# A change to a kernel

A Trainium2 kernel in raw Bass. Each change is traced through the code before it is run; then its result is given, and at the end why.

## The inputs

From the reference program:

~~~python
kernel_name = 'mk_adj_ffn_d2_adj_r2_5e0f9f'
~~~

The reference program's inputs, by name, type and shape:

~~~text
x: float32 [16, 512, 128]
adj: float32 [512, 512]
L0_gnn_W: float32 [128, 128]
L0_gnn_a: float32 [256, 1]
L0_ffn_W_in: float32 [128, 644]
L0_ffn_conv_w: float32 [384, 4]
L0_ffn_conv_b: float32 [384]
L0_ffn_dt_bias: float32 [4]
L0_ffn_A_log: float32 [4]
L0_ffn_D: float32 [4]
L0_ffn_norm_w: float32 [256]
L0_ffn_W_out: float32 [256, 128]
L0_ffn_W_lin: float32 [128, 128]
L0_ffn_b_lin: float32 [128]
L1_gnn_alpha_train: float32 [512]
L1_gnn_w: float32 [128, 128]
L1_gnn_d: float32 [128]
L1_gnn_fc_in_w: float32 [128, 128]
L1_gnn_fc_in_b: float32 [128]
L1_ffn_Wr: float32 [128, 8]
L1_ffn_br: float32 [8]
L1_ffn_W1: float32 [8, 128, 128]
L1_ffn_b1: float32 [8, 128]
L1_ffn_g1: float32 [8, 128]
L1_ffn_be1: float32 [8, 128]
L1_ffn_m1: float32 [8, 128]
L1_ffn_v1: float32 [8, 128]
L1_ffn_W2: float32 [8, 128, 128]
L1_ffn_b2: float32 [8, 128]
L1_ffn_g2: float32 [8, 128]
L1_ffn_be2: float32 [8, 128]
L1_ffn_m2: float32 [8, 128]
L1_ffn_v2: float32 [8, 128]
L1_ffn_Wo: float32 [8, 128, 128]
L1_ffn_bo: float32 [8, 128]
~~~

## The kernel

This version passes the check below. Parts that the changes do not touch are left out, as marked.

~~~python
from contextlib import ExitStack
from math import comb
import concourse.bass as bass
from concourse import mybir
F32 = mybir.dt.float32
F32R = mybir.dt.float32r
ALU = mybir.AluOpType
ACT = mybir.ActivationFunctionType
P = 128
B, N, D = 16, 512, 128
T = N // P
Q = B * T
# ... lines 13 to 18 left out
EXPERTS = 8
# ... lines 20 to 24 left out
def wait_apart(eng, sem, value, seen):
    wait(eng, sem, value)
    eng.sem_inc(seen, 1)
# ... lines 28 to 70 left out
class Halves:
    def __init__(self, mem, name, *shape):
        self.high = mem.sb(name + "_high", *shape, dt=F32R)
        self.low = mem.sb(name + "_low", *shape, dt=F32R)
        self.seen = self.high[tuple(slice(None) for _ in shape)].bitcast(F32)
    def at(self, *index):
        return self.high[(slice(None), *index)], self.low[(slice(None), *index)]
# ... lines 78 to 102 left out
def setup(nc, m, IN):
    with ExitStack() as stack:
        mem = Memory(nc, stack)
        S = mem.sem
# ... lines 107 to 136 left out
        with nc.Block() as block:
            @block.sync
            def _(sp):
# ... lines 140 to 144 left out
                for dst, name, form in ((m.W1, "L1_ffn_W1", "e d h -> d e h"), (m.W2, "L1_ffn_W2", "e d h -> d e h"),
                                        (m.W3, "L1_ffn_Wo", "e d h -> d e h")):
# ... lines 147 to 149 left out
            def _(pool):
# ... lines 151 to 164 left out
                for k, at in enumerate((32, 72)):
# ... lines 166 to 174 left out
            def _(act):
# ... lines 176 to 185 left out
                for k, name in enumerate(("b1", "g1", "be1", "m1", "v1", "b2", "g2", "be2", "m2", "v2")):
# ... lines 187 to 195 left out
                def keep_power(k, dst, ts):
                    for t in ts:
                        act.wait_ge(S("L_product"), T * k + t + 1)
                        act.activation(dst[:, t, :], bank[4 + t][:, :], ACT.Copy).then_inc(S("L_copied"), 1)
# ... lines 200 to 202 left out
                act.activation(WT[:, :], bank[0][:, 0:256], ACT.Copy).then_inc(S("turned_copied"), 1)
                act.wait_ge(S("turned"), 2)
                act.activation(WOT[:, :], bank[1][:, 0:256], ACT.Copy).then_inc(S("turned_copied"), 1)
# ... lines 206 to 209 left out
                act.activation(BT[:, :], bank[0][:, 256:336], ACT.Copy).then_inc(S("bn_turned_copied"), 1)
                act.wait_ge(S("fc_b_products"), 1)
                act.activation(m.CR[:, :], bank[1][0:3, 0:384], ACT.Copy)
# ... lines 213 to 276 left out
            def _(dve):
# ... lines 278 to 322 left out
                for k, (at, n) in enumerate(((2, 1), (3, 2), (5, 4))):
# ... lines 324 to 337 left out
                last = [0] * 9
                for k in range(9):
                    done += 1
                    last[k] = done
                    dve.tensor_scalar(m.E[:, k, :], FRP[:, STEPS - k, :], float(comb(STEPS, k)), None,
                                      ALU.mult).then_inc(S("E_terms"), 1)
                for r in range(STEPS):
                    for k in range(STEPS - r):
                        dve.wait_ge(S("E_terms"), last[k])
                        done += 1
                        last[k] = done
# ... lines 349 to 351 left out
                for k in range(2):
# ... lines 353 to 355 left out
                    dve.tensor_tensor(c, bb, mm_, ALU.subtract).then_inc(S("bn"), 1)
# ... lines 357 to 361 left out
def attention(nc, m):
    with ExitStack() as stack:
        mem = Memory(nc, stack)
        S = mem.sem
# ... lines 366 to 381 left out
        with nc.Block() as block:
            @block.gpsimd
            def _(pool):
                over_batches(pool, lambda b, u, first, last: make_rstd(pool, m, S("stats1_kept"), b))
            @block.vector
            def _(dve):
                def norm(b, u):
                    wait(dve, S("h_turned"), b - 1)
                    for t in range(T):
                        q = b * T + t
                        dve.tensor_scalar(H[u][:, t, :], m.X[:, bass.ds(q * P, P)], m.MV[:, bass.ds(q, 1), 0],
                                          m.RSTD[:, bass.ds(q, 1)], ALU.subtract, ALU.mult).then_inc(S("h_ready"), 1)
# ... lines 394 to 400 left out
                def columns(b, u):
                    s1 = WH[u][:, :, 128]
                    dve.wait_ge(S("masked"), b * T + T)
                    dve.wait_ge(S("wh_ready"), b + 1)
                    dve.tensor_tensor(C[u][:, 1, :], s1, C[u][:, 0, :], ALU.add).then_inc(S("cols"), 1)
                    dve.wait_ge(S("cols"), b * 4 + 1)
                    dve.scalar_tensor_tensor(out=C[u][:, 2, :], in0=C[u][:, 1, :], scalar=LEAK, in1=C[u][:, 1, :],
                                             op0=ALU.mult, op1=ALU.max).then_inc(S("cols"), 1)
                    dve.wait_ge(S("cols"), b * 4 + 2)
                    dve.tensor_tensor(C[u][:, 3, :], s1, C[u][:, 2, :], ALU.subtract).then_inc(S("cols"), 1)
                    dve.scalar_tensor_tensor(out=C[u][:, 4, :], in0=s1, scalar=LEAK, in1=C[u][:, 2, :],
                                             op0=ALU.mult, op1=ALU.subtract).then_inc(S("cols"), 1)
                def score(b, u, t):
                    if t == 0:
                        dve.wait_ge(S("cols"), b * 4 + 4)
                    dve.wait_ge(S("leaky_made"), b * T + t + 1)
                    dve.scalar_tensor_tensor(out=ZM[u][:, t, :], in0=ZM[u][:, t, :], scalar=C[u][:, 3, t:t + 1],
                                             in1=V2[:, t, :], op0=ALU.add, op1=ALU.max).then_inc(S("scored"), 1)
                def update(b, u):
                    dve.wait_ge(S("exped"), b * T + T)
                    dve.reciprocal(RC[:, :], C[u][:, 5, :]).then_inc(S("recip"), 1)
                    dve.wait_ge(S("recip"), b + 1)
                    for t in range(T):
                        dve.wait_ge(S("mixed"), b * T + T)
                        xt = m.X[:, bass.ds((b * T + t) * P, P)]
                        dve.scalar_tensor_tensor(out=xt, in0=b_o[:, t * P:(t + 1) * P], scalar=RC[:, t:t + 1], in1=xt,
                                                 op0=ALU.mult, op1=ALU.add).then_inc(S("x1"), 1)
                def stats(b):
                    wait_apart(dve, S("x1"), b * T + T, m.waited)
                    wait_apart(dve, S("stats1_known"), b * T, m.waited)
                    for t in range(T):
                        dve.bn_stats(ST[:, t, :], m.X[:, bass.ds((b * T + t) * P, P)]).then_inc(S("stats1"), 1)
                def means(b):
                    wait_apart(dve, S("stats1"), b * T + T, m.waited)
                    wait_apart(dve, S("stats1_kept"), b, m.waited)
                    for t in range(T):
                        dve.bn_aggr(MVS[:, t, :], ST[:, t, :]).then_inc(S("stats1_known"), 1)
                def keep(b):
                    dve.wait_ge(S("stats1_known"), b * T + T)
                    keep_stats(dve, m, MVS, b, S("stats1_kept"))
                norm(0, 0)
                norm(1, 1)
                mask(0, 0, range(T))
                columns(0, 0)
                def body(b, u, first, one_ahead, two_ahead):
                    for t in range(T):
                        score(b, u, t)
                    if not first:
                        update(b - 1, 1 - u)
                    if one_ahead:
                        mask(b + 1, 1 - u, (0, 1))
                    if not first:
                        stats(b - 1)
                    if one_ahead:
                        mask(b + 1, 1 - u, (2, 3))
                    if not first:
                        means(b - 1)
                    if one_ahead:
                        columns(b + 1, 1 - u)
                    if not first:
                        keep(b - 1)
                    if two_ahead:
                        norm(b + 2, u)
                turns(dve, body)
                update(B - 1, 1)
                stats(B - 1)
                means(B - 1)
                keep(B - 1)
            @block.tensor
            def _(pe):
                def transposes(b, u):
                    wait(pe, S("ht_ready"), b)
                    for t in range(T):
                        pe.wait_ge(S("h_ready"), b * T + t + 1)
                        mm = pe.transpose(b_ht[:, t * P:(t + 1) * P], H[u][:, t, :], m.IDENT[:, :])
                    mm.then_inc(S("h_turned"), 1)
                def project(b, u):
                    pe.wait_ge(S("ht_ready"), b + 1)
                    wait(pe, S("masked"), (b - 1) * T)
                    pe.matmul(b_s2[u][:, :], m.WA2B[:, :], HTS[u][:, :], start=True, stop=True).then_inc(S("s2_ready"), 1)
                    wait(pe, S("wh_ready"), b)
                    for t in range(T):
                        at = 130 * (t % 2)
                        mm = pe.matmul(b_wh[t // 2][:, at:at + 130], HTS[u][:, t * P:(t + 1) * P], m.WEXT[:, :],
                                       start=True, stop=True)
                    mm.then_inc(S("wh_product"), 1)
                def turn(b, u, t):
                    pe.wait_ge(S("exped"), b * T + t + 1)
                    wait(pe, S("probs_t"), b * T + t - 1)
                    for s in range(T):
                        mm = pe.transpose(b_pt[t % 2][:, s * P:(s + 1) * P], PS[:, t, s * P:(s + 1) * P], m.IDENT[:, :])
                    mm.then_inc(S("probs_turned"), 1)
                def mix(b, u, t):
                    pe.wait_ge(S("probs_t"), b * T + t + 1)
                    if t == 0:
                        wait(pe, S("x1"), b * T)
                    for s in range(T):
                        mm = pe.matmul(b_o[:, t * P:(t + 1) * P], PT[t % 2][:, s, :], WH[u][:, s, 0:128],
                                       start=(s == 0), stop=(s == T - 1))
                    mm.then_inc(S("mixed"), 1)
                for u in range(2):
                    transposes(u, u)
                    project(u, u)
                def body(b, u, first, one_ahead, two_ahead):
                    turn(b, u, 0)
                    turn(b, u, 1)
                    mix(b, u, 0)
                    turn(b, u, 2)
                    mix(b, u, 1)
                    turn(b, u, 3)
                    mix(b, u, 2)
                    if two_ahead:
                        transposes(b + 2, u)
                    mix(b, u, 3)
                    if two_ahead:
                        project(b + 2, u)
                turns(pe, body)
            @block.scalar
            def _(act):
                def keep_ht(b, u):
                    act.wait_ge(S("h_turned"), b + 1)
                    wait(act, S("wh_product"), b - 1)
                    act.activation(HTS[u][:, :], b_ht[:, :], ACT.Copy).then_inc(S("ht_ready"), 1)
                def keep_wh(b, u):
                    act.wait_ge(S("wh_product"), b + 1)
                    wait(act, S("mixed"), (b - 1) * T)
                    wait(act, S("cols"), (b - 1) * 4)
                    act.activation(WH[u][:, 0:2, :], b_wh[0][:, 0:260].rearrange("p (t n) -> p t n", t=2), ACT.Copy)
                    act.activation(WH[u][:, 2:4, :], b_wh[1][:, 0:260].rearrange("p (t n) -> p t n", t=2), ACT.Copy)\
                       .then_inc(S("wh_ready"), 1)
                def leaky(b, u):
                    act.wait_ge(S("cols"), b * 4 + 4)
                    wait(act, S("scored"), b * T)
                    for t in range(T):
                        act.activation(V2[:, t, :], ZM[u][:, t, :], ACT.Identity, bias=C[u][:, 4, t:t + 1], scale=LEAK)\
                           .then_inc(S("leaky_made"), 1)
                def exp(b, u, t):
                    act.wait_ge(S("scored"), b * T + t + 1)
                    if t == 0:
                        wait(act, S("recip"), b - 1)
                        wait(act, S("probs_turned"), b * T)
                    act.activation(PS[:, t, :], ZM[u][:, t, :], ACT.Exp, accum_out=C[u][:, 5, t:t + 1])\
                       .then_inc(S("exped"), 1)
                def evacuate(b, t):
                    act.wait_ge(S("probs_turned"), b * T + t + 1)
                    wait(act, S("mixed"), b * T + t - 1)
                    act.activation(PT[t % 2][:, :, :], tiles(b_pt[t % 2][:, :]), ACT.Copy).then_inc(S("probs_t"), 1)
                for u in range(2):
                    keep_ht(u, u)
                    keep_wh(u, u)
                leaky(0, 0)
                def body(b, u, first, one_ahead, two_ahead):
                    exp(b, u, 0)
                    exp(b, u, 1)
                    evacuate(b, 0)
                    exp(b, u, 2)
                    evacuate(b, 1)
                    exp(b, u, 3)
                    evacuate(b, 2)
                    evacuate(b, 3)
                    if two_ahead:
                        keep_ht(b + 2, u)
                    if one_ahead:
                        leaky(b + 1, 1 - u)
                    if two_ahead:
                        keep_wh(b + 2, u)
                turns(act, body)
        retire(nc, mem)
def normalise(nc, m, name, extra):
    with ExitStack() as stack:
        mem = Memory(nc, stack)
        S = mem.sem
        H = [mem.sb(f"{name}_h{u}", P, T, P) for u in range(2)]
        HTS = [mem.sb(f"{name}_ht{u}", P, N) for u in range(2)]
        b_ht = mem.banks(f"{name}_b_ht", 2)
        x = extra(nc, m, mem, H, HTS)
        with nc.Block() as block:
            @block.gpsimd
            def _(pool):
                over_batches(pool, lambda *a: x.pool(pool, *a))
            @block.vector
            def _(dve):
                x.dve_start(dve)
                def norm(b, u):
                    wait(dve, S("h_turned"), b - 1)
                    x.wait_h_free(dve, b)
                    for t in range(T):
                        q = b * T + t
                        dve.tensor_scalar(H[u][:, t, :], m.X[:, bass.ds(q * P, P)], m.MV[:, bass.ds(q, 1), 0],
                                          m.RSTD[:, bass.ds(q, 1)], ALU.subtract, ALU.mult).then_inc(S("h_ready"), 1)
                norm(0, 0)
                norm(1, 1)
                def body(b, u, first, one_ahead, two_ahead):
                    if two_ahead:
                        norm(b + 2, u)
                    x.dve(dve, b, u)
                turns(dve, body)
                x.dve_end(dve)
            @block.tensor
            def _(pe):
                def turn(b, u):
                    wait(pe, S("ht_ready"), b - 1)
                    for t in range(T):
                        pe.wait_ge(S("h_ready"), b * T + t + 1)
                        mm = pe.transpose(b_ht[u][:, t * P:(t + 1) * P], H[u][:, t, :], m.IDENT[:, :])
                    mm.then_inc(S("h_turned"), 1)
                def body(b, u, first, last):
                    if not last:
                        turn(b + 1, 1 - u)
# ... lines 610 to 615 left out
            def _(act):
                def body(b, u, first, last):
# ... lines 618 to 620 left out
                    act.activation(HTS[u][:, :], b_ht[u][:, :], ACT.Copy).then_inc(S("ht_ready"), 1)
# ... lines 622 to 624 left out
            def _(sp):
                def body(b, u, first, last):
# ... lines 627 to 632 left out
def mamba_steps(nc, m, mem, H, HTS):
    S = mem.sem
# ... lines 635 to 662 left out
    def dve_end(e):
# ... lines 664 to 667 left out
        e.scalar_tensor_tensor(out=flat(EX[:, :, :]), in0=flat(U[:, :, :]), scalar=1.0, in1=flat(EX[:, :, :]),
                               op0=ALU.subtract, op1=ALU.subtract).then_inc(S("dt_rest"), 1)
# ... lines 670 to 673 left out
        e.tensor_tensor(LN[:, :, :], LN[:, :, :], EX[:, :, :], ALU.subtract).then_inc(S("dt_rest"), 1)
# ... lines 675 to 684 left out
    def pe_end(e):
        e.wait_ge(S("dA_ready"), 1)
        for k, mask in enumerate((m.LE, m.GT, m.ONES)):
            e.matmul(b_sum[k][:, 0:Q * HEADS], mask[:, :], flat(m.DA[:, :, :]), start=True, stop=True)\
             .then_inc(S("dA_sums"), 1)
    def act_end(act):
# ... lines 691 to 696 left out
        for k, dst in enumerate((m.EA, m.DD, m.CD)):
# ... lines 698 to 700 left out
    def pool(e, b, u, first, last):
# ... lines 702 to 708 left out
def mamba(nc, m):
    with ExitStack() as stack:
        mem = Memory(nc, stack)
        S = mem.sem
# ... lines 713 to 743 left out
        def after(b, u, c, chunks=1):
            return (b, u, c + chunks) if c + chunks < T else (b + 1, 1 - u, c + chunks - T)
        def before(b, u, c):
            return (b, u, c - 1) if c else (b - 1, 1 - u, T - 1)
        def slot(u, k):
            return (5 * u + k) % 2
        with nc.Block() as block:
            @block.sync
            def _(sp):
# ... lines 753 to 755 left out
                def body(b, u, first, last):
                    if not last:
# ... lines 758 to 767 left out
            def _(pe):
                def project(b, u, k):
# ... lines 770 to 773 left out
                    elif k == 1:
# ... lines 775 to 833 left out
                def finish(b, u, c):
                    k = c % 2
                    q = T * b + c
                    pe.wait_ge(S("yt_ready"), q + 1)
                    wait(pe, S("x2"), q)
                    pe.wait_ge(S("cb_masked"), min(q + 3, Q) if isinstance(q, int) else q + 3)
                    for g in range(2):
                        mm = pe.matmul(b_o[:, 0:P], YT[k][:, g, :], m.WF[:, g, :], start=(g == 0), stop=(g == 1))
                    mm.then_inc(S("out_product"), 1)
# ... lines 843 to 845 left out
                def body(b, u, first, last):
                    for c in range(T):
                        if c < T - 1:
                            if not last:
                                project(b + 1, 1 - u, c)
                            scores(b, u, c + 1)
                        elif not last:
# ... lines 853 to 855 left out
                        if not (first and c == 0):
                            turn_y(*before(b, u, c))
                        outputs(b, u, c)
                        if not (first and c == 0):
                            finish(*before(b, u, c))
                over_batches(pe, body)
                turn_y(B - 1, 1, T - 1)
                finish(B - 1, 1, T - 1)
            @block.scalar
            def _(act):
# ... lines 866 to 869 left out
                                   scale=m.CW[:, g, 3:4]).then_inc(S("tap_ready"), 1)
                def gate(b, u, k):
                    act.wait_ge(S("z_product"), 2 * b + k + 1)
                    wait(act, S("y_ready"), T * (b - 1))
                    act.activation(ZS[u][:, 2 * k:2 * k + 2, :], b_pj[slot(u, 3 + k)][:, :].rearrange("p (t n) -> p t n", t=2),
                                   ACT.Silu).then_inc(S("z_ready"), 1)
                def silu(b, u, g):
                    act.wait_ge(S("conv_ready"), 3 * b + g + 1)
                    wait(act, S("outputs"), T * (b - 1))
                    act.activation(XC[u][:, g, :], CV[u][:, g, :], ACT.Silu).then_inc(S("xbc_ready"), 1)
                def scores(b, u, c):
                    k = c % 2
                    q = T * b + c
                    act.wait_ge(S("x_turned"), q + 1)
                    wait(act, S("x_scaled"), 3 * (q - 1))
                    wait(act, S("outputs"), q - 1)
                    wait(act, S("state_products"), 3 * b + (c - 1 if c else 0))
                    act.activation(XH[k][:, :], b_x[:, 0:320], ACT.Copy).then_inc(S("xh_ready"), 1)
                    act.wait_ge(S("seg_sums"), q + 1)
                    act.activation(ES[k][:, :, :], b_seg[:, :].rearrange("p (h l) -> p h l", h=HEADS), ACT.Exp)\
                       .then_inc(S("seg_exp"), 1)
                def finish(b, u, c):
                    k = c % 2
                    q = T * b + c
                    act.wait_ge(S("y_ready"), q + 1)
                    wait(act, S("rms_ready"), q - 1)
                    wait(act, S("squared"), q)
                    act.activation(SQ[:, :], Y[k][:, :], ACT.Square, accum_out=RS[k][:, 0:1]).then_inc(S("squared"), 1)
                    act.wait_ge(S("y_turned"), q + 1)
                    wait(act, S("out_product"), q - 1)
                    act.activation(YT[k][:, :, :], b_yt[:, 0:256].rearrange("p (g l) -> p g l", g=2), ACT.Copy)\
                       .then_inc(S("yt_ready"), 1)
                for g in range(3):
                    tap(0, 0, g)
                for k in range(2):
                    gate(0, 0, k)
                for g in range(3):
                    silu(0, 0, g)
                scores(0, 0, 0)
                def body(b, u, first, last):
                    for c in range(T):
                        if c < T - 1:
                            if not last:
                                tap(b + 1, 1 - u, c)
                            scores(b, u, c + 1)
                        elif not last:
                            for g in range(3):
                                silu(b + 1, 1 - u, g)
                            for k in range(2):
                                gate(b + 1, 1 - u, k)
                            scores(b + 1, 1 - u, 0)
                        if c:
                            finish(b, u, c - 1)
                        elif not first:
                            finish(b - 1, 1 - u, T - 1)
                over_batches(act, body)
                finish(B - 1, 1, T - 1)
            @block.gpsimd
            def _(pool):
                def rhs(b, u, c):
                    k = c % 2
                    wait_apart(pool, S("seg_sums"), T * b + c - 1, m.waited)
                    pool.tensor_tensor(SR[k][:, :, :], m.LE[:, :].unsqueeze(1).broadcast_to([P, HEADS, P]),
                                       over_heads(m.DA, b, c, P), ALU.mult).then_inc(S("seg_rhs"), 1)
                def scale(b, u, c):
                    k = c % 2
                    q = T * b + c
                    wait(pool, S("outputs"), q - 1)
                    wait(pool, S("state_products"), 3 * b + (c - 1 if c else 0))
                    wait(pool, S("y_ready"), q - 1)
                    wait_apart(pool, S("xh_ready"), q + 1, m.waited)
                    xh = heads(XH[k][:, 0:INNER])
                    pool.tensor_tensor(heads(XDT[k][:, :]), xh, over_heads(m.DTS, b, c), ALU.mult).then_inc(S("x_scaled"), 1)
                    pool.tensor_tensor(heads(XW[k][:, :]), xh, over_heads(m.DD, b, c), ALU.mult).then_inc(S("x_scaled"), 1)
                    pool.tensor_tensor(heads(XD[k][:, :]), xh, m.DH[:, :].unsqueeze(2).broadcast_to([P, HEADS, HD]),
                                       ALU.mult).then_inc(S("x_scaled"), 1)
                def rms(b, u, c):
                    k = c % 2
                    q = T * b + c
                    pool.wait_ge(S("squared"), q + 1)
                    wait_apart(pool, S("x2"), q - 1, m.waited)
                    pool.tensor_scalar(RS[k][:, 1:2], RS[k][:, 0:1], 1.0 / INNER, LN_EPS, ALU.mult, ALU.add)\
                        .then_inc(S("mean_square"), 1)
                    pool.wait_ge(S("mean_square"), q + 1)
                    pool.tensor_tensor(RS[k][:, 1:2], RS[k][:, 1:2], m.MHALF[:, 0:1], ALU.pow).then_inc(S("rms_ready"), 1)
                rhs(0, 0, 0)
                rhs(0, 0, 1)
                scale(0, 0, 0)
                def body(b, u, first, last):
                    for c in range(T):
                        if not (last and c + 2 >= T):
                            rhs(*after(b, u, c, 2))
                        if not (last and c + 1 >= T):
                            scale(*after(b, u, c))
                        if not (first and c == 0):
                            rms(*before(b, u, c))
                        if c == 0 and two_before(b):
                            make_rstd(pool, m, S("stats_kept"), b - 2)
                over_batches(pool, body)
                rms(B - 1, 1, T - 1)
                make_rstd(pool, m, S("stats_kept"), B - 2)
                make_rstd(pool, m, S("stats_kept"), B - 1)
            @block.vector
            def _(dve):
# ... lines 974 to 1031 left out
                def gate(b, u, c):
                    q = T * b + c
                    y = Y[c % 2][:, :]
                    dve.wait_ge(S("y_summed"), q + 1)
                    if c % 2 == 0:
                        dve.wait_ge(S("z_ready"), 2 * b + c // 2 + 1)
                    dve.tensor_tensor(y, y, ZS[u][:, c, :], ALU.mult).then_inc(S("y_ready"), 1)
                def finish(b, u, c):
                    q = T * b + c
                    dve.wait_ge(S("out_product"), q + 1)
                    dve.wait_ge(S("rms_ready"), q + 1)
                    xq = m.X[:, bass.ds(q * P, P)]
                    dve.scalar_tensor_tensor(out=xq, in0=b_o[:, 0:P], scalar=RS[c % 2][:, 1:2], in1=xq, op0=ALU.mult,
                                             op1=ALU.add).then_inc(S("x2"), 1)
# ... lines 1046 to 1063 left out
                def body(b, u, first, last):
                    for c in range(T):
                        more = not (last and c == T - 1)
                        taps = c < T - 1 and not last
# ... lines 1068 to 1086 left out
                        if not (first and c == 0):
                            finish(*before(b, u, c))
# ... lines 1089 to 1091 left out
                        gate(b, u, c)
                over_batches(dve, body)
                finish(B - 1, 1, T - 1)
# ... lines 1095 to 1098 left out
def ode(nc, m):
    with ExitStack() as stack:
        mem = Memory(nc, stack)
        S = mem.sem
# ... lines 1103 to 1124 left out
        with nc.Block() as block:
            @block.gpsimd
            def _(pool):
                pool.memset(V[:, :, :], 1.0).then_inc(S("ones_ready"), 1)
                def body(b, u, first, last):
                    pool.wait_ge(S("h_high"), b + 1)
                    wait(pool, S("z_product"), 3 * (b - 1))
                    pool.tensor_tensor(HS[u].low[:, :, :], H[u][:, :, :], HS[u].seen[:, :, :], ALU.subtract)\
# ... lines 1133 to 1144 left out
            def _(dve):
                def norm(b, u):
                    wait(dve, S("z_product"), 3 * (b - 1))
                    wait(dve, S("h_high"), b - 1)
                    wait(dve, S("h_low"), b - 1)
                    for t in range(T):
                        q = b * T + t
                        dve.tensor_scalar(H[u][:, t, :], m.X[:, bass.ds(q * P, P)], m.MV[:, bass.ds(q, 1), 0],
                                          m.RSTD[:, bass.ds(q, 1)], ALU.subtract, ALU.mult).then_inc(S("h_ready"), 1)
                def z_low(b, u):
                    wait(dve, S("h_begun"), b)
                    for k, bank in enumerate((b_x, *b_z)):
                        dve.wait_ge(S("z_high"), 3 * b + k + 1)
                        dve.tensor_tensor(ZS.low[:, k, :], bank[:, :], ZS.seen[:, k, :], ALU.subtract)\
                           .then_inc(S("z_low"), 1)
                def g_low(b, u):
                    wait(dve, S("h8"), b)
                    for k in range(2):
                        dve.wait_ge(S("g_high"), 2 * b + k + 1)
                        dve.tensor_tensor(GS.low[:, 2 * k:2 * k + 2, :], tiles(b_g[k][:, :], 2),
                                          GS.seen[:, 2 * k:2 * k + 2, :], ALU.subtract).then_inc(S("g_low"), 1)
# ... lines 1166 to 1179 left out
                norm(0, 0)
                norm(1, 1)
                for k in range(4):
                    for t in range(T):
                        dve.wait_ge(S("const_high"), T * k + t + 1)
                        dve.tensor_tensor(LP[k].low[:, t, :], L_POWERS[k][:, t, :], LP[k].seen[:, t, :], ALU.subtract)\
                           .then_inc(S("const_low"), 1)
                dve.wait_ge(S("const_high"), 4 * T + 1)
                dve.tensor_tensor(ES.low[:, :, :], m.E[:, :, :], ES.seen[:, :, :], ALU.subtract).then_inc(S("const_low"), 1)
# ... lines 1189 to 1192 left out
                def body(b, u, first, one_ahead, two_ahead):
                    if not first:
                        update(b - 1, 1 - u)
                    if two_ahead:
                        norm(b + 2, u)
# ... lines 1198 to 1203 left out
            def _(act):
                def h_high(b, u):
                    act.wait_ge(S("h_ready"), b * T + T)
                    wait(act, S("z_product"), 3 * (b - 1))
                    act.activation(HS[u].high[:, :, :], H[u][:, :, :], ACT.Copy).then_inc(S("h_high"), 1)
                def z_high(b, u):
                    wait(act, S("h_begun"), b)
                    for k, bank in enumerate((b_x, *b_z)):
                        act.wait_ge(S("z_product"), 3 * b + k + 1)
                        act.activation(ZS.high[:, k, :], bank[:, :], ACT.Copy).then_inc(S("z_high"), 1)
                def g_high(b, u):
                    wait(act, S("h8"), b)
                    for k in range(2):
                        act.wait_ge(S("g_product"), 2 * b + k + 1)
                        act.activation(GS.high[:, 2 * k:2 * k + 2, :], tiles(b_g[k][:, :], 2), ACT.Copy)                           .then_inc(S("g_high"), 1)
                def keep_h8(b):
                    act.wait_ge(S("h8"), b + 1)
                    wait(act, S("h8_turned"), b)
                    act.activation(HTS[:, :], b_ht[:, :], ACT.Copy).then_inc(S("h8_kept"), 1)
                for k in range(4):
                    for t in range(T):
                        act.activation(LP[k].high[:, t, :], L_POWERS[k][:, t, :], ACT.Copy).then_inc(S("const_high"), 1)
                act.activation(ES.high[:, :, :], m.E[:, :, :], ACT.Copy).then_inc(S("const_high"), 1)
                h_high(0, 0)
                act.wait_ge(S("ones_product"), 1)
                act.activation(V[:, :, 1:3], b_h[0][:, 0:2 * T].rearrange("p (t k) -> p t k", t=T), ACT.Copy)\
# ... lines 1230 to 1233 left out
                act.activation(VT[:, :], b_h[1][0:3, :], ACT.Copy).then_inc(S("ones_kept"), 1)
                for k in range(2):
                    act.wait_ge(S("const_g_product"), k + 1)
                    act.activation(GC[:, 2 * k:2 * k + 2, :], tiles(b_h[k][:, :], 2), ACT.Copy).then_inc(S("const_g"), 1)
                g_high(0, 0)
                def body(b, u, first, one_ahead, two_ahead):
                    if one_ahead:
                        z_high(b + 1, 1 - u)
                    if two_ahead:
# ... lines 1243 to 1248 left out
            def _(pe):
# ... lines 1250 to 1293 left out
                for t in range(T):
                    for k, mat in enumerate((m.LT, m.L2T)):
# ... lines 1296 to 1313 left out
                for t in range(T):
                    at = slice(t * P, (t + 1) * P)
                    pe.matmul(b_ht[:, at], VT[:, at], m.CR[:, 0:P], start=True, stop=False)
                    for k, mat in enumerate((m.L3T, m.L6T)):
# ... lines 1318 to 1322 left out
                def body(b, u, first, last):
                    h_from_z(b)
                    h_from_g(b, 1)
                    if not last:
                        z(b + 1, 1 - u)
                    h_from_g(b, 2)
                    if not last:
# ... lines 1330 to 1333 left out
def router(nc, m, mem, H, HTS):
    S = mem.sem
    FE = mem.sb("feat_sum", P, T, P)
    FT = mem.sb("feat_t", P, N)
    LG = mem.sb("logits", P, T, EXPERTS)
    CO = mem.sb("router_cols", P, 2, T)
    W8 = mem.sb("router_rows", EXPERTS, N)
    b_f = mem.banks("rt_b", 6)
    per_expert = [P, T, EXPERTS]
    def pool(e, b, u, first, last):
        e.wait_ge(S("h_ready"), b * T + T)
        if first:
            e.tensor_copy(FE[:, :, :], H[u][:, :, :]).then_inc(S("feat_added"), 1)
        else:
            e.wait_ge(S("feat_added"), b)
            e.tensor_tensor(FE[:, :, :], FE[:, :, :], H[u][:, :, :], ALU.add).then_inc(S("feat_added"), 1)
    def pe_start(pe):
        for k in range(4):
            for e in range(4):
                mm = pe.matmul(b_f[2 + k][:, e * P:(e + 1) * P], m.BNA[:, 4 * k + e:4 * k + e + 1].broadcast_to([P, P]),
                               m.IDENT[:, :], start=True, stop=True)
            mm.then_inc(S("scales_wide"), 1)
    def pe_end(pe):
        pe.wait_ge(S("feat_added"), B)
        for t in range(T):
            mm = pe.transpose(b_f[0][:, t * P:(t + 1) * P], FE[:, t, :], m.IDENT[:, :])
        mm.then_inc(S("feat_turned"), 1)
        pe.wait_ge(S("feat_ready"), 1)
        for t in range(T):
            mm = pe.matmul(b_f[1][:, EXPERTS * t:EXPERTS * (t + 1)], FT[:, t * P:(t + 1) * P], m.WR[:, :],
                           start=True, stop=True)
        mm.then_inc(S("logits"), 1)
        pe.wait_ge(S("router_ready"), 1)
        for t in range(T):
            mm = pe.transpose(b_f[0][0:EXPERTS, t * P:(t + 1) * P], LG[:, t, :], m.IDENT[:, :])
        mm.then_inc(S("router_turned"), 1)
        pe.wait_ge(S("scaled"), 4)
        for e in range(EXPERTS):
            k = e % 4
            wait(pe, S("wide_copied"), e - 3)
            for t in range(T):
                mm = pe.matmul(b_f[2 + k][:, t * P:(t + 1) * P], LG[:, t, e:e + 1].broadcast_to([P, P]), m.IDENT[:, :],
                               start=True, stop=True)
            mm.then_inc(S("wide"), 1)
        pe.wait_ge(S("router_rows"), 1)
        for t in range(T):
            mm = pe.matmul(b_f[1][:, t * P:(t + 1) * P], W8[:, t * P:(t + 1) * P], m.BO[:, :], start=True, stop=True)
        mm.then_inc(S("out_bias"), 1)
    def act_end(act):
        act.wait_ge(S("scaled"), 4)
        for k, w in enumerate((m.W1, m.W2, m.W3)):
            act.activation(m.WS[k].high[:, :, :], w[:, :, :], ACT.Copy).then_inc(S("weights_high"), 1)
        act.wait_ge(S("feat_turned"), 1)
        act.activation(FT[:, :], b_f[0][:, :], ACT.Copy, scale=1.0 / B).then_inc(S("feat_ready"), 1)
        act.wait_ge(S("logits_shifted"), 1)
        act.activation(LG[:, :, :], LG[:, :, :], ACT.Exp).then_inc(S("router_exp"), 1)
        for e in range(EXPERTS):
            act.wait_ge(S("wide"), e + 1)
            act.activation(m.RW[:, e, :], b_f[2 + e % 4][:, :], ACT.Copy).then_inc(S("wide_copied"), 1)
    def dve_start(dve):
        for k in range(4):
            w = (m.W1, m.W2)[k // 2][:, 4 * (k % 2):4 * (k % 2) + 4, :]
            dve.wait_ge(S("scales_wide"), k + 1)
            dve.tensor_tensor(w, w, tiles(b_f[2 + k][:, :]), ALU.mult).then_inc(S("scaled"), 1)
    def dve_end(e):
        for k, w in enumerate((m.W1, m.W2, m.W3)):
            e.wait_ge(S("weights_high"), k + 1)
            e.tensor_tensor(m.WS[k].low[:, :, :], w[:, :, :], m.WS[k].seen[:, :, :], ALU.subtract)
        e.wait_ge(S("logits"), 1)
        e.tensor_tensor(LG[:, :, :], b_f[1][:, 0:T * EXPERTS].rearrange("p (t e) -> p t e", t=T),
                        m.BR[:, :].unsqueeze(1).broadcast_to(per_expert), ALU.add).then_inc(S("softmax"), 1)
        e.wait_ge(S("softmax"), 1)
        e.tensor_reduce(CO[:, 0, :], LG[:, :, :], mybir.AxisListType.X, ALU.max).then_inc(S("softmax"), 1)
        e.wait_ge(S("softmax"), 2)
        e.tensor_tensor(LG[:, :, :], LG[:, :, :], CO[:, 0, :].unsqueeze(2).broadcast_to(per_expert), ALU.subtract)\
         .then_inc(S("logits_shifted"), 1)
        e.wait_ge(S("router_exp"), 1)
        e.tensor_reduce(CO[:, 0, :], LG[:, :, :], mybir.AxisListType.X, ALU.add).then_inc(S("softmax"), 1)
        e.wait_ge(S("softmax"), 3)
        e.reciprocal(CO[:, 1, :], CO[:, 0, :]).then_inc(S("softmax"), 1)
        e.wait_ge(S("softmax"), 4)
        e.tensor_tensor(LG[:, :, :], LG[:, :, :], CO[:, 1, :].unsqueeze(2).broadcast_to(per_expert), ALU.mult)\
         .then_inc(S("router_ready"), 1)
        e.wait_ge(S("router_turned"), 1)
        e.tensor_copy(W8[:, :], b_f[0][0:EXPERTS, :]).then_inc(S("router_rows"), 1)
        e.wait_ge(S("out_bias"), 1)
        e.tensor_copy(m.YB[:, :], b_f[1][:, :])
    return Extra(pe_end, act_end, dve_end, pool, wait_h_free=lambda dve, b: wait(dve, S("feat_added"), b - 1),
                 dve_start=dve_start, pe_start=pe_start)
def experts(nc, m, out):
    with ExitStack() as stack:
        mem = Memory(nc, stack)
        m.RW = mem.sb("router_wide", P, EXPERTS, N)
        m.YB = mem.sb("expert_bias", P, N)
        WS = m.WS = [Halves(mem, f"ex_w{k}", P, EXPERTS, P) for k in range(3)]
        normalise(nc, m, "moe", router)
        S = mem.sem
        HB = [mem.sb(f"ex_ht{u}", P, N) for u in range(2)]
        HS = [Halves(mem, f"ex_ht{u}", P, N) for u in range(2)]
        R1 = [mem.sb(f"ex_r1_{k}", P, N) for k in range(4)]
        H1 = [Halves(mem, f"ex_h1_{k}", P, N) for k in range(4)]
        R2 = [mem.sb(f"ex_r2_{k}", P, N) for k in range(2)]
        HW = [mem.sb(f"ex_hw_{k}", P, N) for k in range(2)]
        HWS = [Halves(mem, f"ex_hw_{k}", P, N) for k in range(4)]
        YT = mem.sb("ex_y_turned", P, N)
        O = [mem.sb(f"ex_out{u}", P, N) for u in range(2)]
        b_1 = mem.banks("ex_b_1", 2)
        b_2 = mem.banks("ex_b_2", 2)
        b_yt = mem.banks("ex_b_y_turned", 2)
        b_y = mem.banks("ex_b_y", 2)
        E = EXPERTS
        every = slice(None)
        def ahead(b, u, e):
            return (b, u, e + 2) if e < E - 2 else (b + 1, 1 - u, e + 2 - E)
        def behind(b, u, e):
            return (b, u, e - 2) if e >= 2 else (b - 1, 1 - u, e - 2 + E)
        with nc.Block() as block:
            @block.sync
            def _(sp):
                def load(b, u):
                    wait_apart(sp, S("ht_high"), b - 1, m.waited)
                    wait_apart(sp, S("ht_low"), b - 1, m.waited)
                    sp.dma_start(HB[u][:, :], m.HT[:, bass.ds(b * N, N)]).then_inc(S(f"ht_loaded{u}"), 16)
                def body(b, u, first, one_ahead, two_ahead):
                    if two_ahead:
                        load(b + 2, u)
                    wait_apart(sp, S("x4"), b + 1, m.waited)
                    sp.dma_start(out[bass.ds(b, 1)].rearrange("o (t p) d -> p (o t) d", p=P), tiles(O[u][:, :]))\
                      .then_inc(S(f"stored{u}"), 16)
                load(0, 0)
                load(1, 1)
# ... lines 1465 to 1469 left out
            def _(pool):
                def ht_low(b, u):
                    pool.wait_ge(S("ht_high"), b + 1)
                    wait(pool, S("product1"), E * (b - 1))
                    pool.tensor_tensor(HS[u].low[:, :], HB[u][:, :], HS[u].seen[:, :], ALU.subtract)\
# ... lines 1475 to 1480 left out
                def body(b, u, first, last):
                    for e in range(E):
# ... lines 1483 to 1485 left out
                        if e == 4 and not last:
# ... lines 1487 to 1490 left out
            def _(pe):
                def layer1(b, u, e):
# ... lines 1493 to 1496 left out
                    in_halves(pe, b_1[e % 2][:, :], WS[0].at(e, every), HS[u].at(every), True, True)\
                        .then_inc(S("product1"), 1)
                def layer2(b, u, e):
# ... lines 1500 to 1502 left out
                    in_halves(pe, b_2[e % 2][:, :], WS[1].at(e, every), H1[e % 4].at(every), True, True)\
                        .then_inc(S("product2"), 1)
                def layer3(b, u, e):
# ... lines 1506 to 1508 left out
                    in_halves(pe, b_yt[u][:, :], WS[2].at(e, every), HWS[e % 4].at(every), e == 0, e == E - 1)\
# ... lines 1510 to 1518 left out
                def body(b, u, first, last):
                    for e in range(E):
                        if not (last and e >= E - 2):
# ... lines 1522 to 1532 left out
            def _(act):
                def ht_high(b, u):
                    act.wait_ge(S(f"ht_loaded{u}"), (b - u) * 8 + 16)
                    wait(act, S("product1"), E * (b - 1))
                    act.activation(HS[u].high[:, :], HB[u][:, :], ACT.Copy).then_inc(S("ht_high"), 1)
# ... lines 1538 to 1542 left out
                def h1_high(b, u, e):
                    act.wait_ge(S("relu1"), E * b + e + 1)
                    act.activation(H1[e % 4].high[:, :], R1[e % 4][:, :], ACT.Copy).then_inc(S("h1_high"), 1)
# ... lines 1546 to 1551 left out
                def keep_y(b, u):
                    act.wait_ge(S("product3"), E * b + E)
                    wait(act, S("y_turned"), b)
                    act.activation(YT[:, :], b_yt[u][:, :], ACT.Copy).then_inc(S("y_kept"), 1)
# ... lines 1556 to 1559 left out
                def body(b, u, first, last):
                    for e in range(E):
                        if not (last and e >= E - 2):
                            relu1(*ahead(b, u, e))
                        relu2(b, u, e)
                        if not (last and e >= E - 2):
# ... lines 1566 to 1568 left out
                        if e == 3 and not last:
# ... lines 1570 to 1573 left out
            def _(dve):
                def h1_low(b, u, e):
# ... lines 1576 to 1578 left out
                    dve.tensor_tensor(H1[k].low[:, :], R1[k][:, :], H1[k].seen[:, :], ALU.subtract)\
                       .then_inc(S("h1_low"), 1)
                def weigh_high(b, u, e):
                    dve.wait_ge(S("relu2"), E * b + e + 1)
                    wait(dve, S("product3"), E * b + e - 3)
                    dve.tensor_tensor(HWS[e % 4].high[:, :], R2[e % 2][:, :], m.RW[:, e, :], ALU.mult)\
                       .then_inc(S("hw_high"), 1)
                def weigh_low(b, u, e):
                    dve.wait_ge(S("hw_full"), E * b + e + 1)
                    dve.wait_ge(S("hw_high"), E * b + e + 1)
                    dve.tensor_tensor(HWS[e % 4].low[:, :], HW[e % 2][:, :], HWS[e % 4].seen[:, :], ALU.subtract)\
# ... lines 1590 to 1597 left out
                def body(b, u, first, last):
                    for e in range(E):
                        weigh_high(b, u, e)
                        if not (last and e >= E - 2):
# ... lines 1602 to 1608 left out
def build(nc, IN, out):
    with ExitStack() as stack:
# ... lines 1611 to 1630 left out
        m.W1 = sb("w1", P, 8, 128)
        m.W2 = sb("w2", P, 8, 128)
        m.W3 = sb("w3", P, 8, 128)
# ... lines 1634 to 1686 left out
~~~

## The check

Each version is built for the chip and then run in the instruction-level simulator with its race detector on. The run must end, and the outputs must be finite and agree with the reference within bounds. A version can fail by a data race, a semaphore race, a deadlock, NaN or inf, wrong values, a read of memory that it has not written, or a refusal by the build. The simulator fills memory that was never written with NaN and refuses most reads of bytes that still belong to an earlier tile.

## Change 1, to the kernel above

~~~diff
--- before.py
+++ after.py
@@ -913,15 +913,17 @@
                                 tap(b + 1, 1 - u, c)
                             scores(b, u, c + 1)
                         elif not last:
-                            for g in range(3):
-                                silu(b + 1, 1 - u, g)
-                            for k in range(2):
-                                gate(b + 1, 1 - u, k)
+                            silu(b + 1, 1 - u, 0)
+                            silu(b + 1, 1 - u, 1)
+                            gate(b + 1, 1 - u, 0)
+                            finish(b, u, c - 1)
+                            gate(b + 1, 1 - u, 1)
+                            silu(b + 1, 1 - u, 2)
                             scores(b + 1, 1 - u, 0)
-                        if c:
-                            finish(b, u, c - 1)
-                        elif not first:
-                            finish(b - 1, 1 - u, T - 1)
+                        if c < T - 1 and not (first and c == 0):
+                            finish(*before(b, u, c))
+                    if last:
+                        finish(b, u, T - 2)
                 over_batches(act, body)
                 finish(B - 1, 1, T - 1)
             @block.gpsimd
~~~

### Trace

1. The hunks, in order.
- One hunk, in `mamba`, in `body` of `block.scalar`. In the `elif not last` branch (c = 3), the loops `silu` 0,1,2 then `gate` 0,1 become `silu` 0, `silu` 1, `gate` 0, `finish(b, u, c - 1)`, `gate` 1, `silu` 2, then `scores(b + 1, 1 - u, 0)`. Buffers: CV, XC, ZS, SQ, RS, YT, Y; banks `b_pj`, `b_yt`. Semaphores: `xbc_ready`, `z_ready`, `squared`, `yt_ready`.
- The trailing `if c: ... elif not first:` becomes `if c < T - 1 and not (first and c == 0): finish(*before(b, u, c))`.
- New after the chunk loop: `if last: finish(b, u, T - 2)`.

2. Is every `finish` still issued once, in order? With T = 4:
- b = 0 (first): c = 0 none; c = 1 gives chunk 0; c = 2 gives chunk 1; c = 3 gives chunk 2 inside the branch.
- Middle b: c = 0 gives `before(b, u, 0)` = (b-1, 1-u, 3); c = 1, 2 give chunks 0, 1; c = 3 gives chunk 2 inside the branch.
- b = 15 (last): c = 0 gives chunk 3 of batch 14; c = 1, 2 give chunks 0, 1; at c = 3 the branch is skipped and `if last` gives T - 2 = 2. The line after `over_batches` gives chunk 3.
The chunk order is the old one, so counts on `squared` and `yt_ready` keep their meaning.

3. Are the operands and parities intact? `before` is defined in `mamba` next to `after`, ahead of the block, and is already called by the other engines there. `finish` takes k = c % 2, so chunk 2 uses Y[0], RS[0], YT[0] as before. No new buffer or operand form appears.

4. Do the reordered `gate` and `silu` calls keep count order? `silu` still runs g = 0, 1, 2 and `gate` k = 0, 1, so `xbc_ready` reaches 3(b+1)+g+1 with g and `z_ready` reaches 2(b+1)+k+1 with k. Meanings hold; what moves is when they are reached relative to `finish`.

5. What does the moved `finish(b, u, 2)` wait for? For b = 0, q = 2: `act.wait_ge(S("y_ready"), q + 1)` is 3; `wait(act, S("rms_ready"), q - 1)` is 1; `squared` 2; then `act.wait_ge(S("y_turned"), q + 1)` is 3; `out_product` 1.
- `y_ready` = 3 comes from vector `gate(0, 0, 2)`, the last call of that engine's trip c = 2. Its ZS needs `z_ready` >= 2, reached in the scalar start-up by `gate(0, 0, k)`. The printed lines show nothing there needing the new-batch `silu` 2.
- `rms_ready` 1 and `out_product` 1 belong to chunk 0, already finished by the scalar queue at c = 1.
The remaining question is `y_turned` = 3.

6. When does TensorE issue `turn_y(0, 0, 2)`? Its body at c = 3 runs `elif not last:` with three lines left out, then `turn_y(*before(b, u, c))` = `turn_y(0, 0, 2)`, then `outputs(0, 0, 3)`, then `finish(0, 0, 2)`. What the three lines hold matters.
- The printed branch for c < 3 calls `scores(b, u, c + 1)`, covering chunks 1 to 3 only. Chunk 0 of batch b + 1 has to be scored before `outputs(b + 1, 1 - u, 0)` in the next trip, whose own `scores` call is for chunk 1.
- After the gap, the rest of the trip is printed whole: `turn_y`, `outputs`, `finish`. So the call for (b + 1, 1 - u, 0) fits only in the gap, ahead of `turn_y`.
- A printed wait agrees: TensorE `finish(0, 0, 2)` waits `cb_masked` >= q + 3 = 5, the mask of batch 1's chunk 0, so that chunk's product is issued before this point of the same queue.
The body of TensorE's `scores` is itself left out; its inputs are inferred next.

7. Does batch 1's chunk 0 scoring need `silu(1, 1, 2)`? Scalar `scores` copies `b_x[:, 0:320]` into XH after `x_turned`. `XH[k][:, 0:INNER]` holds the x part, and the output projection sums two groups of P = 128 over YT, so INNER is 256. Columns 256 to 319 are therefore turned from channels past the first two groups of XC: group 2. `silu` with g = 2 writes `XC[u][:, 2, :]` and raises `xbc_ready` to 3·1 + 3 = 6. A correct turn of chunk 0 cannot start before that; the passing kernel must hold TensorE for it.

8. The two queues by hand, b = 0, c = 3, after the change.
- Scalar: `silu(1,1,0)` raises `xbc_ready` to 4, `silu(1,1,1)` to 5, `gate(1,1,0)` raises `z_ready` to 3, then `finish(0,0,2)`: the Square runs, and the queue stops at `y_turned` >= 3.
- TensorE: `scores(1,1,0)` stops for group 2 of XC, `xbc_ready` = 6. `turn_y(0,0,2)` stands behind it, so `y_turned` stays 2.
- `silu(1,1,2)`, the only source of 6, stands behind the scalar wait.
The Trainium skill states that ScalarE's queue is strict FIFO and that TensorE's matmuls start and complete in program order; only weight loads are pulled ahead. Neither engine steps past its wait, so the cycle has no exit.

9. Could another engine break the cycle? `y_turned` is raised only by TensorE's turn, and `xbc_ready` only by the scalar `silu`. GpSimd and VectorE produce neither. In the old order, all three `silu` calls and both gates preceded `finish(b, u, 2)`, which opened TensorE's `scores` first. That dependency is what the move inverts.

10. Remaining places. `gate(1,1,1)` waits `z_product` >= 4 from TensorE's projections, which may sit in the same gap; it lies after the stuck wait and is never reached. The `if last` call has no next-batch scoring in front of TensorE's `turn_y`, since `elif not last` is skipped there, so b = 15 alone would go through.

11. Weighing. The chunk sequence, counts and operands survive; no race was met before the stop. The cycle scalar `finish(0,0,2)` → `y_turned` → TensorE `scores(1,1,0)` → `xbc_ready` 6 → `silu(1,1,2)` → scalar `finish` occurs on every schedule in batch 0. It leans on hidden lines only for the placement of `scores`, which the printed call order fixes. The forecast is a deadlock.

Verdict before the run: it deadlocks (chance of passing: 4 in 100).

### Result

The version deadlocked.

~~~text
DeadlockException: Deadlock detected!
simulate(): machine quiescent with 5 timeline(s) still parked — deadlock:
  Core 0: ACT waits for PE, PE waits for ACT.
  The program has branches, so an instruction said to be still to come may never run.
  Core 0: ACT is stuck at I-4025 (EventSemaphore, just before kernel.py:900): y_turned (Sem203) is 2 and must be >= 3. PE I-3182 (Matmult, kernel.py:832) would add 1, but comes 10 instructions after I-3168, where PE is stuck; 21 more instructions would add to it.
  Core 0: PE is stuck at I-3168 (EventSemaphore, just before kernel.py:795): xbc_ready (Sem181) is 5 and must be >= 6. ACT I-4030 (Activation, kernel.py:879) would add 1, but comes 3 instructions after I-4025, where ACT is stuck; 12 more instructions would add to it.
  Core 0: PL is stuck at I-4577 (EventSemaphore, just before kernel.py:944): xh_ready (Sem188) is 4 and must be >= 5. ACT I-4035 (Activation, kernel.py:887) would add 1, but comes 6 instructions after I-4025, where ACT is stuck; 19 more instructions would add to it.
  Core 0: DVE is stuck at I-5218 (EventSemaphore, just before kernel.py:990): cb_product (Sem195) is 4 and must be >= 5. PE I-3178 (Matmult, kernel.py:806) would add 1, but comes 7 instructions after I-3168, where PE is stuck; 19 more instructions would add to it.
  Core 0: SP is stuck at I-2979 (EventSemaphore, just before kernel.py:761): xbc_ready (Sem181) is 5 and must be >= 6. ACT I-4030 (Activation, kernel.py:879) would add 1, but comes 3 instructions after I-4025, where ACT is stuck; 12 more instructions would add to it.
~~~

## Trying a fix

Step 8 found this cycle. ACT is stuck at `y_turned` 2, needing 3; PE is stuck at `xbc_ready` 5, needing 6, which `silu(b + 1, 1 - u, 2)` would raise behind `finish`. The repair must issue that `silu` before `finish`; the second `gate` can stay behind.

~~~diff
--- before.py
+++ after.py
@@ -916,8 +916,8 @@
                             silu(b + 1, 1 - u, 0)
                             silu(b + 1, 1 - u, 1)
+                            silu(b + 1, 1 - u, 2)
                             gate(b + 1, 1 - u, 0)
                             finish(b, u, c - 1)
                             gate(b + 1, 1 - u, 1)
-                            silu(b + 1, 1 - u, 2)
                             scores(b + 1, 1 - u, 0)
                         if c < T - 1 and not (first and c == 0):
~~~

The third `silu` now raises `xbc_ready` to 6 before ScalarE waits for `y_turned`, so TensorE can score the new chunk and reach `turn_y`. Counts and space stay the same. `finish` still precedes the second `gate` and ScalarE's `scores`. A second deadlock would need a left-out TensorE wait before `turn_y` for one of those two. Bank alternation makes that unlikely for `gate`, and the chunk-0 `rms_ready` needs neither, so a pass is likely. Chance of passing: 87 in 100.

The patched version passed the check.

The pass confirms that `silu(b + 1, 1 - u, 2)` ahead of `finish` is enough in the check; the patched version was not run on a chip. It cures the fault; of the order that the change set up, `finish` and both `gate` calls no longer precede that third `silu`. The second `gate` and `scores` stay behind `finish`. That TensorE needs neither before `turn_y` was a guess at left-out lines, which the pass bears out.

## Why change 1 failed

The rule comes from the code and the message: two in-order queues deadlock when each waits for an increment that lies behind the other's wait. Before the change, all three `silu` calls stood ahead of `finish(b, u, c - 1)`, which protected these lines.

On a chip. The version would hang too (not run): the Trainium skill's TensorE page calls ScalarE's queue strict FIFO and keeps matmuls in program order, and neither queue can pass its wait.

The trace in hindsight. The forecast was right, and step 8 decided it: the message shows its two waits with the same values, in batch 0.

Step 6 inferred from the printed call order that the left-out lines call `scores` for the next batch before `turn_y`, and step 7 inferred that it needs group 2 of XC. The message settles the effect of both, since PE's `xbc_ready` wait precedes the matmul that would raise `y_turned`. The function that holds that wait is still not printed. Step 11 was therefore wrong that the argument leans on hidden lines only for the placement of `scores`: it leaned as well on the wait inside the left-out body of `scores`.

Step 10's claim about b = 15 was never reached by the failing version. The patched version keeps the `if last` call and ran to the end, which agrees with it.

To carry over. When a call that waits on another engine is moved earlier in an in-order queue, list the increments it now overtakes, and check whether the other engine needs one of them, directly or through a third engine, before it can make the awaited increment.
